# A change to a kernel

A Trainium2 kernel in raw Bass. Each change is traced through the code before it is run; then its result is given, and at the end why.

## The inputs

From the reference program:

~~~python
kernel_name = 'mk_early_fusion_d1_tok_img1024_r4_bdf444'
~~~

The reference program's inputs, by name, type and shape:

~~~text
x: float32 [64, 3, 84, 84]
txt: float32 [64, 77, 256]
L0_tok_pixel_masks: float32 [4, 1, 168, 168]
L0_tok_conv_w: float32 [256, 3, 14, 14]
L0_tok_class_emb: float32 [256]
L0_tok_la_ln_q_g: float32 [256]
L0_tok_la_ln_q_b: float32 [256]
L0_tok_la_wq: float32 [256, 256]
L0_tok_la_ln_kv_g: float32 [256]
L0_tok_la_ln_kv_b: float32 [256]
L0_tok_la_wkv: float32 [256, 512]
L0_tok_la_proj_w: float32 [256, 256]
L0_tok_la_proj_b: float32 [256]
L0_tok_ga_ln_q_g: float32 [256]
L0_tok_ga_ln_q_b: float32 [256]
L0_tok_ga_wq: float32 [256, 256]
L0_tok_ga_ln_kv_g: float32 [256]
L0_tok_ga_ln_kv_b: float32 [256]
L0_tok_ga_wkv: float32 [256, 512]
L0_tok_ga_proj_w: float32 [256, 256]
L0_tok_ga_proj_b: float32 [256]
L0_tok_mod_w: float32 [256, 256]
L0_tok_mod_b: float32 [256]
L0_attn_w_qkv: float32 [768, 256]
L0_attn_b_qkv: float32 [768]
L0_attn_w_out: float32 [256, 256]
L0_attn_b_out: float32 [256]
L0_ffn_w_gate: int32 [768, 256]
L0_ffn_w_up: int32 [768, 256]
L0_ffn_w_down: int32 [256, 768]
~~~

## The kernel

This version passes the check below. Parts that the changes do not touch are left out, as marked.

~~~python
import math
from contextlib import ExitStack
import concourse.bass as bass
from concourse import mybir
F32 = mybir.dt.float32
F32R = mybir.dt.float32r
I32 = mybir.dt.int32
ALU = mybir.AluOpType
ACT = mybir.ActivationFunctionType
AX = mybir.AxisListType
P = 128
C = 256
CK = C // P
B = 64
H8, DH = 8, 32
WIN = 9
NW = 4
RT = B * NW // P
NT = RT * WIN
KP, KN = 118, 5
PATCH = 3 * 14 * 14
KL = PATCH - KP * (KN - 1)
TOK_SCALE = C ** -0.5
LN_EPS = 1e-5
TXT = 77
S = NW + 1 + TXT
T = B * S
NH, HD = 16, 16
HID = 768
HK = HID // P
G = 8
NG = B // G
TG = G * S
HALF = TG // 2
SH = G // 2
ROWS = [0, 128, 256, 384, 512, TG - P]
NR = len(ROWS)
PAIR = 2 * S
SC = NH * S
VD = HD + 1
VS = 32
VW = (NH - 1) * VD + VS
COS_EPS = 1e-7
POWER = -3.2
HALF_PI = 1.5707963267948966
# ... lines 46 to 48 left out
SCALE_Q = 1.0 / 127.0
LN_EXP = "natural_log_exp_and_others"
SIG_ATAN = "sigmoid_and_others"
class Names:
    def __init__(self, nc, stack):
        self.nc, self.stack = nc, stack
    def sb(self, name, *shape, dt=F32):
        return self.stack.enter_context(self.nc.sbuf_tensor(name, [P, *shape], dt))
    def sem(self, name):
        return self.stack.enter_context(self.nc.semaphore(name))
class Weights:
    def __init__(self, mem):
# ... lines 61 to 70 left out
        self.gu_lo = mem.sb("w_gate_up_lo", CK, 2 * HID, dt=F32R)
        self.d = mem.sb("w_down", HK, C)
def tokenizer(nc, a, w, ps, h_all):
    with ExitStack() as stack:
# ... lines 75 to 79 left out
        gu_float = gu_int.bitcast(F32)
        d_int = ints[:, CK * 2 * HID:CK * 2 * HID + HK * C].rearrange("p (k n) -> p k n", k=HK)
        used = [CK * 2 * HID + HK * C]
        def late(*shape):
            n = math.prod(shape)
            view = patches[:].rearrange("p k n -> p (k n)")[:, used[0]:used[0] + n]
            used[0] += n
            assert used[0] <= KN * NT * P
            names = "abc"[:len(shape)]
            spec = f"p ({' '.join(names)}) -> p {' '.join(names)}"
            return view.rearrange(spec, **dict(zip(names[:-1], shape[:-1])))
# ... lines 91 to 162 left out
        def cols(bank, c, n):
            return ps[:, bank, c:c + n]
        @block.sync
        def _(sync):
            def patch_load(j):
                c0, c1 = j * WIN * P, (j + 1) * WIN * P
                sync.dma_start(patches[0:KP, 0:KN - 1, c0:c1],
                               a["patches"][0:KP * (KN - 1), c0:c1].rearrange("(k p) n -> p k n", p=KP)
                               ).then_inc(patches_loaded[j], 16)
                sync.dma_start(patches[0:KL, KN - 1, c0:c1], a["patches"][KP * (KN - 1):PATCH, c0:c1]
                               ).then_inc(patches_loaded[j], 16)
# ... lines 174 to 242 left out
            def rsqrt(dst, var, got, n, done):
                act.wait_ge(got, n)
                act.activation(dst, var, ACT.Ln, bias=LN_EPS).then_inc(act_step, 1)
                act_count[0] += 1
                act.wait_ge(act_step, act_count[0])
                act.activation(dst, dst, ACT.Exp, scale=-0.5).then_inc(done, 1)
            def evac_pe(t):
                act.wait_ge(conv_done, t + 1)
                act.activation(pe[:, t, :], cols(t % 4, 0, C), ACT.Copy).then_inc(pe_ready, 1)
            def evac_kv(t):
                act.wait_ge(kv_done, t + 1)
                act.activation(kv[:, t, :], cols(6 + t % 2, 0, 2 * C), ACT.Copy).then_inc(kv_ready, 1)
# ... lines 255 to 287 left out
        def _(dve):
            count = [0]
            def link(ins):
                count[0] += 1
                ins.then_inc(dve_step, 1)
                dve.wait_ge(dve_step, count[0])
            def step(ins):
                count[0] += 1
                ins.then_inc(dve_step, 1)
            def stats(st_, mv_, x, done):
                link(dve.bn_stats(st_, x))
                dve.bn_aggr(mv_, st_).then_inc(done, 1)
            def patch_stats(j):
                for t in range(j * WIN, (j + 1) * WIN):
                    dve.wait_ge(pe_ready, t + 1)
                    step(dve.bn_stats(st[:, t, :], pe[:, t, :]))
                dve.wait_ge(dve_step, count[0])
                for t in range(j * WIN, (j + 1) * WIN):
                    last = dve.bn_aggr(mv[:, t, :], st[:, t, :])
                    step(last) if t < (j + 1) * WIN - 1 else last.then_inc(mv_ready, 1)
            def patch_hats(j):
                dve.wait_ge(rstd_ready, j + 1)
                dve.wait_ge(mv_ready, j + 1)
                for t in range(j * WIN, (j + 1) * WIN):
                    dve.tensor_scalar(hat[:, t, :], pe[:, t, :], mv[:, t, 0:1], rstd[:, t:t + 1],
                                      ALU.subtract, ALU.mult).then_inc(hat_done, 1)
            def window_mean(j):
                link(dve.tensor_reduce(red[:, j, :], pe[:, j * WIN:(j + 1) * WIN, :].rearrange("p n c -> p c n"),
                                       AX.X, ALU.add))
                link(dve.tensor_scalar(red[:, j, :], red[:, j, :], 1.0 / WIN, None, ALU.mult))
                stats(rst[:, j, :], rmv[:, j, :], red[:, j, :], red_mv_ready)
            def gained(dst, bank, c0, gb):
                for c in range(CK):
                    ins = dve.tensor_scalar(dst[:, c, :], cols(bank, c0 + c * P, P), gains[:, gb, c:c + 1],
                                            gains[:, gb + 1, c:c + 1], ALU.mult, ALU.add)
                    if c < CK - 1:
                        step(ins)
                return ins
            def kvT_tile(t):
                dve.wait_ge(tr_done, t + 1)
                if t >= 4:
                    dve.wait_ge(kv_done, t - 3)
                gained(kvT[:, t % 4], 4 + t % 2, 0, 2).then_inc(kvT_ready, 1)
# ... lines 331 to 420 left out
        def _(pe_):
            def conv(t):
                pe_.wait_ge(patches_loaded[t // WIN], 32)
                if t >= 4:
                    pe_.wait_ge(pe_ready, t - 3)
                for k in range(KN):
                    kk = KP if k < KN - 1 else KL
                    last = pe_.matmul(cols(t % 4, 0, C), patches[0:kk, k, t * P:(t + 1) * P], conv_w[0:kk, k, :],
                                      start=(k == 0), stop=(k == KN - 1))
                last.then_inc(conv_done, 1)
            def transposes(bank, c0, src, done):
                for c in range(CK):
                    last = pe_.transpose(cols(bank, c0 + c * P, P), src[:, c * P:(c + 1) * P], w.ident[:])
                last.then_inc(done, 1)
            def tr(t):
                pe_.wait_ge(hat_done, t + 1)
                if t >= 2:
                    pe_.wait_ge(kvT_ready, t - 1)
                transposes(4 + t % 2, 0, hat[:, t, :], tr_done)
            def product(out, lhsT, rhs, done, bias=None, m=P):
                extra = [] if bias is None else bias
                for c in range(CK):
                    last = pe_.matmul(out, lhsT[:, c, :], rhs[:, c, :], start=(c == 0),
                                      stop=(c == CK - 1 and not extra))
                for n, r in enumerate(extra):
                    last = pe_.matmul(out, ones[0:1, 0:m], rows[0:1, r, :], start=False, stop=(n == len(extra) - 1))
                last.then_inc(done, 1)
            def kv_tile(t):
                pe_.wait_ge(kvT_ready, t + 1)
                if t >= 2:
                    pe_.wait_ge(kv_ready, t - 1)
                product(cols(6 + t % 2, 0, 2 * C), kvT[:, t % 4], wkv, kv_done)
# ... lines 453 to 513 left out
def transformer(nc, a, w, ps, h_all, out):
    with ExitStack() as stack:
        mem = Names(nc, stack)
        sb, sem = mem.sb, mem.sem
        h_in = sb("h_in", NR, C)
        h_bias = sb("h_bias", NR, C)
        h2 = sb("h2", NR, C)
        x1, x2 = h_in, h_in
        x1T = sb("x1T", CK, TG)
        x2T, x2T_lo = sb("x2T", CK, TG, dt=F32R), sb("x2T_lo", CK, TG, dt=F32R)
        stats = sb("stats", NR, 6)
        mv1, mv2 = sb("mv1", NR, 2), sb("mv2", NR, 2)
        rstd1, rstd2 = sb("rstd1", NR), sb("rstd2", NR)
        qT, qT_lo = sb("qT", CK, 2, TG, dt=F32R), sb("qT_lo", CK, 2, TG, dt=F32R)
        kT, kT_lo = sb("kT", CK, TG, dt=F32R), sb("kT_lo", CK, TG, dt=F32R)
        raw = sb("qk_raw", 3, HALF)
        sq = sb("sq", 2, HALF)
        inv = sb("inv_norm", 2, HALF)
        vw_all = sb("v_weighted", G, VW)
        vw = vw_all[:, :, 0:NH * VD].rearrange("p s (h d) -> p s h d", d=VD)
# ... lines 534 to 538 left out
        o = sb("o", 2, C)
        oT = sb("oT", CK, TG)
        hid = sb("hidden", HK, TG)
        sig = sb("sigmoid", 2, HALF)
        act_gate = sig
        h_loaded, hr_loaded = sem("h_loaded"), sem("hr_loaded")
        hb_ready = sem("hb_ready")
        mv1_ready, mv2_ready = sem("mv1_ready"), sem("mv2_ready")
        rstd1_ready, rstd2_ready = sem("rstd1_ready"), sem("rstd2_ready")
        x1_ready, x2_ready = sem("x1_ready"), sem("x2_ready")
        x1_tr, x2_tr = sem("x1_tr"), sem("x2_tr")
        x1T_ready, x2T_ready = sem("x1T_ready"), sem("x2T_ready")
        x2_high = sem("x2_high")
        v_done, v_ready = sem("v_done"), sem("v_ready")
        qk_done, sq_ready, raw_ready = sem("qk_done"), sem("sq_ready"), sem("raw_ready")
        n2_done, n2_ln, inv_ready = sem("n2_done"), sem("n2_ln"), sem("inv_ready")
        unit_ready, hi_ready = sem("unit_ready"), sem("hi_ready")
        q_lo_ready, k_lo_ready = sem("q_lo_ready"), sem("k_lo_ready")
        s_done, clip_ready = sem("s_done"), sem("clip_ready")
        ln_ready, x_ready = sem("ln_ready"), sem("x_ready")
        tanh_ready, atan_ready = sem("tanh_ready"), sem("atan_ready")
        ln_g, a_ready = sem("ln_g"), sem("a_ready")
        mass_ready, rm_ready, vw_ready = sem("mass_ready"), sem("rm_ready"), sem("vw_ready")
        pv_done, outT_ready, out_tr = sem("pv_done"), sem("outT_ready"), sem("out_tr")
        osum_ready, orec_ready, o_ready = sem("osum_ready"), sem("orec_ready"), sem("o_ready")
        pad_ready = sem("pad_ready")
        o_tr = sem("o_tr")
        oT_ready = sem("oT_ready")
        op_done, h2_ready = sem("op_done"), sem("h2_ready")
        gu_done, sig_ready = sem("gu_done"), sem("sig_ready")
        gate_ready, hid_ready = sem("gate_ready"), sem("hid_ready")
        down_done, y_ready = sem("down_done"), sem("y_ready")
        stored = sem("stored")
        rstd_ln = sem("rstd_ln")
        block = stack.enter_context(nc.Block())
        HV = G // 2
        UNITS = 2 * HK
        STEPS_AT = [[], [("logs", 0)], [("logs", 1)],
                    [("logs", 2), ("set", SIG_ATAN), ("tanh", 0)],
                    [("atan", 0), ("set", LN_EXP), ("logs", 3)],
                    [("ln", 0), ("logs", 4)], [("exp", 0), ("logs", 5)], [("logs", 6)]]
        ANGLES_AT = {-1: (1, "tanh"), 1: (2, "tanh"), 3: (3, "tanh"), 5: (1, "atan"), 7: (2, "atan"), 9: (3, "atan")}
        POWERS = [(1, "ln"), (1, "exp"), (2, "ln"), (3, "ln"), (2, "exp"), (3, "exp")]
        MASS_AT = {0: 1, 1: 2, 3: 3}
        X2_AT = 5
        OUT_ON_DVE = {0, 1}
        V_AT = {4: 0, 5: 1, 6: 2, 7: 3}
        DOWN_AT = {-1: (0,), 0: (1,), 1: (2,), 2: (3,), 3: (4,), 4: (5,)}
        JOBS = []
        for s in range(-1, G + 1):
            if 0 <= s < G:
                JOBS.append(("pv", s, 0, outT_ready, G, s))
                JOBS.append(("out", s, 0, o_ready, G, s))
            if s > 0:
                JOBS.append(("oT", s - 1, 0, oT_ready, G, s - 1))
            JOBS += [("down", t, -1, y_ready, NR, t) for t in DOWN_AT.get(s, ())]
            if s in V_AT:
                JOBS.append(("v", V_AT[s], 1, v_ready, 4, V_AT[s]))
        JOBS += [("x1T", n, 2, x1T_ready, 3, n) for n in range(3)]
        JOBS += [("qk", (kind, u), 2, raw_ready if kind == "proj" else n2_ln, 8, u) for kind, u in QK_ORDER]
        JOBS += [("x2T", n, 0, x2T_ready, 3, n) for n in range(3)]
        JOBS += [("gu", (kind, u), 0, gate_ready if kind == "gate" else hid_ready, UNITS, u)
                 for u in range(UNITS) for kind in ("gate", "up")]
        assert len(JOBS) % 4 == 0
        NUMBER = {(j[0], j[1]): n for n, j in enumerate(JOBS)}
        def claim(eng, it, before, now, stage, which):
            n = NUMBER[stage, which]
            bank, back, offs = 4 + n % 4, 0, now
            n -= 4
            while True:
                if n < 0:
                    if back:
                        return bank
                    n, back, offs = n + len(JOBS), 1, before
                _, _, off, read, per, i = JOBS[n]
                if off in offs:
                    eng.wait_ge(read, (it + off - back) * per + i + 1)
                    return bank
                n -= 4
        def bank(b, n, rows=P, c=0):
            return ps[0:rows, b, c:c + n]
        def iterate(eng, body):
            every = {-1, 0, 1, 2}
            body(-2, set(), {2})
            body(-1, {2}, {1, 2})
            body(0, {1, 2}, {0, 1, 2})
            with eng.Fori(1, NG - 2) as it:
                body(it, every, every)
            body(NG - 2, every, {-1, 0, 1})
            body(NG - 1, {-1, 0, 1}, {-1, 0})
            body(NG, {-1, 0}, {-1})
        def unit_place(u, q, k, e=0):
            f, hf = UNIT_OF[u]
            cols = slice(hf * HALF, (hf + 1) * HALF)
            return q[:, f, e, cols] if f < CK else k[:, f - CK, cols]
        @block.sync
        def _(sync):
            rows_in = h_all.rearrange("b s c -> (b s) c")
            rows_out = out.rearrange("b s c -> (b s) c")
            def part(rows, g):
                return rows[g * TG:(g + 1) * TG] if isinstance(g, int) else rows[bass.ds(g * TG, TG)]
            def load(dst, g, done):
                rows = part(rows_in, g)
                sync.dma_start(dst[:, 0:NR - 1, :],
                               rows[0:P * (NR - 1)].rearrange("(t p) c -> p t c", p=P)).then_inc(done, 16)
                sync.dma_start(dst[:, NR - 1, :], rows[TG - P:TG]).then_inc(done, 16)
            def body(it, before, now):
                if 2 in now:
                    if 2 in before:
                        sync.wait_ge(x1_tr, (it + 2) * 3)
                    if 0 in before:
                        sync.wait_ge(x2_tr, (it - 1) * 3 + 3)
                    load(h_in, it + 2, h_loaded)
                if -1 in now:
                    sync.wait_ge(y_ready, it * NR)
                    dst = part(rows_out, it - 1)
                    sync.dma_start(dst[0:P * (NR - 1)].rearrange("(t p) c -> p t c", p=P), h2[:, 0:NR - 1, :]
                                   ).then_inc(stored, 16)
                    rest = TG - P * (NR - 1)
                    sync.dma_start(dst[P * (NR - 1):TG], h2[P - rest:P, NR - 1, :]).then_inc(stored, 16)
                if 1 in now:
                    if 0 in now:
                        sync.wait_ge(h2_ready, (it + 1) * NR)
                    load(h_bias, it + 1, hr_loaded)
            iterate(sync, body)
            sync.wait_ge(stored, 32 * NG)
        @block.gpsimd
        def _(pool):
            pool.memset(vw_all[:, :, NH * VD:VW], 0.0).then_inc(pad_ready, 1)
            def scale_values(it, k):
                pool.wait_ge(rm_ready, it * HV + k + 1)
                for s in (2 * k, 2 * k + 1):
                    last = pool.tensor_tensor(vw[0:S, s, :, 0:HD], vw[0:S, s, :, 0:HD],
                                              vw[0:S, s, :, HD:VD].to_broadcast([S, NH, HD]), ALU.mult)
                last.then_inc(vw_ready, 1)
            def difference(g, s):
                pool.wait_ge(ln_ready, g * G + s + 1)
                pool.tensor_tensor(sc[0:S, s, :], lnp[0:S, s % 2, :], sc[0:S, s, :], ALU.subtract).then_inc(x_ready, 1)
            def add_bias(it):
                pool.wait_ge(hr_loaded, 32 * (it + 1))
                pool.tensor_tensor(h_bias[:], h_bias[:], w.out_bias[:].unsqueeze(1).to_broadcast([P, NR, C]), ALU.add
                                   ).then_inc(hb_ready, 1)
            def body(it, before, now):
                for s in range(G):
                    if 0 in now and s in MASS_AT:
                        scale_values(it, MASS_AT[s])
                    if 0 in now and s == 4:
                        add_bias(it)
                    if 1 in now and s:
                        difference(it + 1, s - 1)
                if 1 in now:
                    difference(it + 1, G - 1)
                for u in range(4, 8 if 2 in now else 0):
                    pool.wait_ge(hi_ready, (it + 2) * 8 + u + 1)
                    pool.tensor_tensor(unit_place(u, qT_lo, kT_lo), raw[:, u % 3, :], unit_place(u, qT, kT),
                                       ALU.subtract).then_inc(k_lo_ready, 1)
                if 1 in now:
                    scale_values(it + 1, 0)
            iterate(pool, body)
        @block.scalar
        def _(act):
            def rstd_order(it, which):
                if isinstance(it, int) and it < 0:
                    return it + 3
                if isinstance(it, int) and it > NG - 3:
                    return NG + it + 1
                return 2 * it + 2 + which
            def rstd(dst, mv, got, g, done, order):
                act.wait_ge(got, g + 1)
                act.activation(dst[:], mv[:, :, 1], ACT.Ln, bias=LN_EPS).then_inc(rstd_ln, 1)
                act.wait_ge(rstd_ln, order)
                act.activation(dst[:], dst[:], ACT.Exp, scale=-0.5).then_inc(done, 1)
            def logs(it, s):
                act.wait_ge(clip_ready, it * 2 * G + 2 * s + 2)
                if s >= 2:
                    act.wait_ge(x_ready, it * G + s - 1)
                act.activation(lnp[0:S, s % 2, :], sc[0:S, s, :], ACT.Ln, bias=1.0)
                act.activation(sc[0:S, s, :], sc[0:S, s, :], ACT.Ln, bias=1.0, scale=-1.0).then_inc(ln_ready, 1)
            def qk_raw(g, u):
                f, hf = UNIT_OF[u]
                b = 4 + NUMBER["qk", ("proj", u)] % 4
                act.wait_ge(qk_done, g * 8 + u + 1)
                if u >= 2:
                    act.wait_ge(n2_done, g * 8 + u - 1)
                act.activation(sq[:, u % 2, :], bank(b, HALF), ACT.Square, bias=w.q_bias[:, f:f + 1]
                               ).then_inc(sq_ready, 1)
                if u >= 3:
                    act.wait_ge(q_lo_ready if u < 7 else k_lo_ready, g * 4 + (u - 3) % 4 + 1)
                act.activation(raw[:, u % 3, :], bank(b, HALF), ACT.Identity, bias=w.q_bias[:, f:f + 1]
                               ).then_inc(raw_ready, 1)
            def qk_norm(g, u):
                b = 4 + NUMBER["qk", ("norm", u)] % 4
                act.wait_ge(n2_done, g * 8 + u + 1)
                if u >= 2:
                    act.wait_ge(unit_ready, g * 8 + u - 1)
                act.activation(inv[:, u % 2, :], bank(b, HALF), ACT.Ln, bias=N2_BIAS, scale=N2_SCALE
                               ).then_inc(n2_ln, 1)
                act.wait_ge(n2_ln, g * 8 + u + 1)
                act.activation(inv[:, u % 2, :], inv[:, u % 2, :], ACT.Exp, bias=N2_SHIFT, scale=-0.5
                               ).then_inc(inv_ready, 1)
            def two(k):
                return sc[0:S, 2 * k:2 * k + 2, :]
            def angle(g, k, step):
                if step == "tanh":
                    act.wait_ge(x_ready, g * G + 2 * k + 2)
                    act.activation(two(k), two(k), ACT.Tanh, scale=0.25).then_inc(tanh_ready, 1)
                else:
                    act.wait_ge(tanh_ready, g * HV + k + 1)
                    act.activation(two(k), two(k), ACT.Arctan).then_inc(atan_ready, 1)
            def sigmoid(g, u):
                b = 4 + NUMBER["gu", ("gate", u)] % 4
                act.wait_ge(gu_done, g * UNITS + u + 1)
                if u >= 2:
                    act.wait_ge(gate_ready, g * UNITS + u - 1)
                act.activation(sig[:, u % 2, :], bank(b, HALF), ACT.Sigmoid).then_inc(sig_ready, 1)
            def power(g, k, step):
                if step == "ln":
                    act.wait_ge(atan_ready, g * HV + k + 1)
                    act.activation(two(k), two(k), ACT.Ln, bias=1.0 + HALF_PI, scale=-2.0).then_inc(ln_g, 1)
                else:
                    act.wait_ge(ln_g, g * HV + k + 1)
                    act.activation(two(k), two(k), ACT.Exp, scale=POWER).then_inc(a_ready, 1)
            def out_turned(it, s):
                act.wait_ge(o_tr, it * G + s + 1)
                act.activation(oT[:, :, s * S:(s + 1) * S],
                               bank(4 + NUMBER["oT", s] % 4, CK * S).rearrange("p (c n) -> p c n", c=CK), ACT.Copy
                               ).then_inc(oT_ready, 1)
            def weighted_out(it, s):
                act.wait_ge(pv_done, it * G + s + 1)
                act.activation(outT[:, s % 2, :], bank(4 + NUMBER["pv", s] % 4, NH * S // 4), ACT.Copy
                               ).then_inc(outT_ready, 1)
            def body(it, before, now):
                if now == {2}:
                    act.preload_act_table_set(LN_EXP)
                for s in range(G):
                    if 0 in now and s not in OUT_ON_DVE:
                        weighted_out(it, s)
                    if s == 2 and 2 in now:
                        rstd(rstd1, mv1, mv1_ready, it + 2, rstd1_ready, rstd_order(it, 1))
                    for step, n in STEPS_AT[s] if 1 in now else ():
                        if step == "logs":
                            logs(it + 1, n)
                        elif step == "set":
                            act.preload_act_table_set(n)
                        elif step in ("tanh", "atan"):
                            angle(it + 1, n, step)
                        else:
                            power(it + 1, n, step)
                    if 0 in now and s:
                        out_turned(it, s - 1)
                if 1 in now:
                    logs(it + 1, G - 1)
                if 0 in now:
                    out_turned(it, G - 1)
                    if 2 not in now:
                        rstd(rstd2, mv2, mv2_ready, it, rstd2_ready, rstd_order(it, 2))
                for u in range(8 if 2 in now else 0):
                    qk_raw(it + 2, u)
                    if u:
                        qk_norm(it + 2, u - 1)
                    if u == X2_AT - 1 and 0 in now:
                        rstd(rstd2, mv2, mv2_ready, it, rstd2_ready, rstd_order(it, 2))
                if 2 in now:
                    qk_norm(it + 2, 7)
                if now & {0, 1}:
                    act.preload_act_table_set(SIG_ATAN)
                for u in range(-1, UNITS):
                    if u >= 0 and 0 in now:
                        sigmoid(it, u)
                    if 1 in now and u in ANGLES_AT:
                        angle(it + 1, *ANGLES_AT[u])
                if 1 in now:
                    act.preload_act_table_set(LN_EXP)
                    for k, step in POWERS:
                        power(it + 1, k, step)
            iterate(act, body)
        @block.vector
        def _(dve):
            def moments(h, mv, done):
                for t in range(NR):
                    last = dve.bn_stats(stats[:, t, :], h[:, t, :])
                dve.drain()
                for t in range(NR):
                    last = dve.bn_aggr(mv[:, t, :], stats[:, t, :])
                last.then_inc(done, 1)
            def moments1(g):
                dve.wait_ge(h_loaded, 32 * (g + 1))
                moments(h_in, mv1, mv1_ready)
            def moments2(g):
                dve.wait_ge(h2_ready, NR * (g + 1))
                moments(h2, mv2, mv2_ready)
            def turned2(g):
                for n in range(3):
                    b = 4 + NUMBER["x2T", n] % 4
                    if n < CK:
                        places = [(slice(0, 4 * P), bank(b, 4 * P), n)]
                    else:
                        tail = bank(b, 4 * P).rearrange("p (c n) -> p c n", c=CK)
                        rest = TG - 5 * P
# ... lines 838 to 847 left out
            def normalise(x, h, mv, rs, mv_got, rs_got, g, done):
                dve.wait_ge(mv_got, g + 1)
                dve.wait_ge(rs_got, g + 1)
                for t in range(NR):
                    dve.tensor_scalar(x[:, t, :], h[:, t, :], mv[:, t, 0:1], rs[:, t:t + 1],
                                      ALU.subtract, ALU.mult).then_inc(done, 1)
            def turned(xT, stage, tr, ready, g):
                for n in range(3):
                    b = 4 + NUMBER[stage, n] % 4
                    dve.wait_ge(tr, g * 3 + n + 1)
                    if n < CK:
                        dve.tensor_copy(xT[:, n, 0:4 * P], bank(b, 4 * P)).then_inc(ready, 1)
                    else:
                        tail = bank(b, 4 * P).rearrange("p (c n) -> p c n", c=CK)
                        rest = TG - 5 * P
                        dve.tensor_copy(xT[:, :, 4 * P:5 * P], tail[:, :, 0:P])
                        dve.tensor_copy(xT[:, :, 5 * P:TG], tail[:, :, 2 * P - rest:2 * P]).then_inc(ready, 1)
            def values(it, k):
                b = 4 + NUMBER["v", k] % 4
                dve.wait_ge(v_done, it * 4 + k + 1)
                for i in range(2):
                    last = dve.tensor_tensor(vw[0:S, 2 * k + i, :, 0:HD],
                                             bank(b, C, S, i * C).rearrange("p (h d) -> p h d", d=HD),
                                             w.v_bias[0:S].rearrange("p (h d) -> p h d", d=HD), ALU.add)
                last.then_inc(v_ready, 1)
            def clip(g, s, q):
                dve.wait_ge(s_done, g * 2 * G + 2 * s + q + 1)
                dve.tensor_scalar(sc[0:S, s, 4 * PAIR * q:4 * PAIR * (q + 1)].rearrange("p (b n) -> p b n", b=2),
                                  ps[0:S, 2 * q:2 * q + 2, 0:2 * PAIR], -1.0 + COS_EPS, 1.0 - COS_EPS,
                                  ALU.max, ALU.min).then_inc(clip_ready, 1)
            def qk_unit(g, u):
                dve.wait_ge(inv_ready, g * 8 + u + 1)
                dve.wait_ge(raw_ready, g * 8 + u + 1)
                dve.scalar_tensor_tensor(out=raw[:, u % 3, :], in0=inv[:, u % 2, :], scalar=1e12,
                                         in1=raw[:, u % 3, :], op0=ALU.min, op1=ALU.mult).then_inc(unit_ready, 1)
            def qk_high(g, u):
                dve.wait_ge(unit_ready, g * 8 + u + 1)
                if u < 4:
                    for e in range(2):
                        last = dve.tensor_scalar(unit_place(u, qT, kT, e), raw[:, u % 3, :], w.head_row[:, e:e + 1],
                                                 None, ALU.mult)
                else:
                    last = dve.tensor_copy(unit_place(u, qT, kT), raw[:, u % 3, :])
                last.then_inc(hi_ready, 1)
            def q_low(g, u):
                dve.wait_ge(hi_ready, g * 8 + u + 1)
                for e in range(2):
                    last = dve.scalar_tensor_tensor(
                        out=unit_place(u, qT_lo, kT_lo, e), in0=raw[:, u % 3, :], scalar=w.head_row[:, e:e + 1],
                        in1=unit_place(u, qT, kT, e), op0=ALU.mult, op1=ALU.subtract)
                last.then_inc(q_lo_ready, 1)
            def mlp_unit(g, u):
                j, hf = u % HK, u // HK
                dve.wait_ge(sig_ready, g * UNITS + u + 1)
                dve.tensor_tensor(act_gate[:, u % 2, :], bank(4 + NUMBER["gu", ("gate", u)] % 4, HALF),
                                  sig[:, u % 2, :], ALU.mult).then_inc(gate_ready, 1)
                dve.wait_ge(gate_ready, g * UNITS + u + 1)
                dve.tensor_tensor(hid[:, j, hf * HALF:(hf + 1) * HALF],
                                  bank(4 + NUMBER["gu", ("up", u)] % 4, HALF), act_gate[:, u % 2, :], ALU.mult
                                  ).then_inc(hid_ready, 1)
            def result(g, t):
                dve.wait_ge(down_done, g * NR + t + 1)
                dve.tensor_tensor(h2[:, t, :], bank(4 + NUMBER["down", t] % 4, C), h2[:, t, :], ALU.add
                                  ).then_inc(y_ready, 1)
            def key_mass(it, k):
                dve.wait_ge(a_ready, it * HV + k + 1)
                dve.wait_ge(v_ready, it * 4 + k + 1)
                dve.tensor_reduce(mass[0:S, k % 2, :], sc[0:S, 2 * k:2 * k + 2, :].rearrange("p s (h q) -> p (s h) q", q=S),
                                  AX.X, ALU.add).then_inc(mass_ready, 1)
                dve.wait_ge(mass_ready, it * HV + k + 1)
                dve.reciprocal(vw[0:S, 2 * k:2 * k + 2, :, HD], mass[0:S, k % 2, :].rearrange("p (s h) -> p s h", h=NH)
                               ).then_inc(rm_ready, 1)
            def weighted_out(it, s):
                dve.wait_ge(pv_done, it * G + s + 1)
                dve.tensor_copy(outT[:, s % 2, :], bank(4 + NUMBER["pv", s] % 4, NH * S // 4)).then_inc(outT_ready, 1)
            def head_out(it, s):
                pv = bank(4 + NUMBER["out", s] % 4, NH * VS, S).rearrange("p (h d) -> p h d", d=VS)
                dve.wait_ge(out_tr, it * G + s + 1)
                dve.tensor_scalar(osum[0:S, s % 2, :], pv[:, :, HD], 1e-12, None, ALU.max).then_inc(osum_ready, 1)
                dve.wait_ge(osum_ready, it * G + s + 1)
                dve.reciprocal(osum[0:S, s % 2, :], osum[0:S, s % 2, :]).then_inc(orec_ready, 1)
                dve.wait_ge(orec_ready, it * G + s + 1)
                if s >= 2:
                    dve.wait_ge(o_tr, it * G + s - 1)
                dve.tensor_tensor(o[0:S, s % 2, :].rearrange("p (h d) -> p h d", d=HD), pv[:, :, 0:HD],
                                  osum[0:S, s % 2, :].unsqueeze(2).to_broadcast([S, NH, HD]), ALU.mult
                                  ).then_inc(o_ready, 1)
            def residual(it, t, before):
                dve.wait_ge(op_done, it * NR + t + 1)
                if t == 0:
                    dve.wait_ge(hb_ready, it + 1)
                    if 0 in before:
                        dve.wait_ge(stored, 32 * it)
                dve.tensor_tensor(h2[:, t, :], bank(t % 4, C), h_bias[:, t, :], ALU.add).then_inc(h2_ready, 1)
            def body(it, before, now):
                out_, score, proj = 0 in now, 1 in now, 2 in now
                down = -1 in now
                for t in DOWN_AT[-1] if down else ():
                    result(it - 1, t)
                if proj:
                    if not out_:
                        moments1(it + 2)
                for s in range(G):
                    if out_ and s in OUT_ON_DVE:
                        weighted_out(it, s)
                    if score:
                        clip(it + 1, s, 0)
                    if out_:
                        head_out(it, s)
                    if score:
                        clip(it + 1, s, 1)
                    if out_ and s in MASS_AT:
                        key_mass(it, MASS_AT[s])
                    for t in DOWN_AT.get(s, ()) if down else ():
                        result(it - 1, t)
                    if score and s in V_AT:
                        values(it + 1, V_AT[s])
                    if proj and out_ and s == 1:
                        moments1(it + 2)
                    if proj and s == 6:
                        normalise(x1, h_in, mv1, rstd1, mv1_ready, rstd1_ready, it + 2, x1_ready)
                if out_:
                    for t in range(NR):
                        residual(it, t, before)
                if proj:
                    turned(x1T, "x1T", x1_tr, x1T_ready, it + 2)
                if out_:
                    moments2(it)
                    if not proj:
                        normalise(x2, h2, mv2, rstd2, mv2_ready, rstd2_ready, it, x2_ready)
                if proj:
                    for u in range(8):
                        if out_ and u == X2_AT:
                            normalise(x2, h2, mv2, rstd2, mv2_ready, rstd2_ready, it, x2_ready)
                        qk_unit(it + 2, u)
                        qk_high(it + 2, u)
                        if u < 4:
                            q_low(it + 2, u)
                if out_:
                    turned2(it)
                if score:
                    key_mass(it + 1, 0)
                if out_:
                    for u in range(UNITS):
                        mlp_unit(it, u)
            iterate(dve, body)
        @block.tensor
        def _(pe):
            def values(it, k, before, now):
                b = claim(pe, it, before, now, "v", k)
                if k == 0:
                    pe.wait_ge(x1T_ready, 3 * (it + 2))
                for i in range(2):
                    c0 = (2 * k + i) * S
                    for c in range(CK):
                        last = pe.matmul(bank(b, C, S, i * C), x1T[:, c, c0:c0 + S], w.v[:, c, :],
                                         start=(c == 0), stop=(c == CK - 1))
                last.then_inc(v_done, 1)
            def scores(it, s, q, before):
                g = it + 1
                if s == 0 and q == 0:
                    pe.wait_ge(hi_ready, 8 * (g + 1))
                    pe.wait_ge(q_lo_ready, 4 * (g + 1))
                    pe.wait_ge(k_lo_ready, 4 * (g + 1))
                    if 0 in before:
                        pe.wait_ge(h2_ready, it * NR)
                if s:
                    pe.wait_ge(clip_ready, g * 2 * G + 2 * (s - 1) + q + 1)
                at = slice(s * S, (s + 1) * S)
                for r in (2 * q, 2 * q + 1):
                    rows = slice(32 * r, 32 * r + 32)
                    for c in range(CK):
                        for n, (k_, q_) in enumerate(((kT, qT), (kT, qT_lo), (kT_lo, qT))):
                            last = pe.matmul(bank(r, PAIR, S, c * PAIR), k_[rows, c, at], q_[rows, c, :, at],
                                             start=(n == 0), stop=(n == 2))
                last.then_inc(s_done, 1)
            def turn(it, x, ready, stage, tr, g, before, now):
                for n in range(3):
                    b = claim(pe, it, before, now, stage, n)
                    if n == 0:
                        pe.wait_ge(ready, g * NR + 4)
                    if n == 2:
                        pe.wait_ge(ready, g * NR + NR)
                    parts = [(t, n) for t in range(4)] if n < CK else [(t, c) for c in range(CK) for t in (4, 5)]
                    for i, (t, c) in enumerate(parts):
                        last = pe.transpose(bank(b, P, P, i * P), x[:, t, c * P:(c + 1) * P], w.ident[:])
                    last.then_inc(tr, 1)
            def qk(it, before, now):
                g = it + 2
                pe.wait_ge(x1T_ready, 3 * g + 2)
                for kind, u in QK_ORDER:
                    b = claim(pe, it, before, now, "qk", (kind, u))
                    f, hf = UNIT_OF[u]
                    if (kind, u) == ("proj", 1):
                        pe.wait_ge(x1T_ready, 3 * (g + 1))
                    if kind == "proj":
                        for c in range(CK):
                            last = pe.matmul(bank(b, HALF), w.qk[:, c, f * P:(f + 1) * P],
                                             x1T[:, c, hf * HALF:(hf + 1) * HALF], start=(c == 0), stop=(c == CK - 1))
                        last.then_inc(qk_done, 1)
                    else:
                        pe.wait_ge(sq_ready, g * 8 + u + 1)
                        pe.matmul(bank(b, HALF), w.head_sum[:], sq[:, u % 2, :], start=True, stop=True
                                  ).then_inc(n2_done, 1)
            def gate_up(it, u, before, now):
                j, hf = u % HK, u // HK
                if j == 0:
                    pe.wait_ge(x2T_ready, 3 * it + 2 + hf)
                for i, kind in enumerate(("gate", "up")):
                    b = claim(pe, it, before, now, "gu", (kind, u))
                    feats, toks = slice(i * HID + j * P, i * HID + (j + 1) * P), slice(hf * HALF, (hf + 1) * HALF)
                    terms = [(w_, x_, c) for c in range(CK) for w_, x_ in ((w.gu, x2T), (w.gu_lo, x2T), (w.gu, x2T_lo))]
                    for n, (w_, x_, c) in enumerate(terms):
                        last = pe.matmul(bank(b, HALF), w_[:, c, feats], x_[:, c, toks],
                                         start=(n == 0), stop=(n == len(terms) - 1))
                last.then_inc(gu_done, 1)
            def down(it, t, before, now):
                b = claim(pe, it, before, now, "down", t)
                if t == 0:
                    pe.wait_ge(hid_ready, UNITS * (it - 1) + HK)
                elif t == HALF // P:
                    pe.wait_ge(hid_ready, UNITS * it)
                for k in range(HK):
                    last = pe.matmul(bank(b, C), hid[:, k, ROWS[t]:ROWS[t] + P], w.d[:, k, :],
                                     start=(k == 0), stop=(k == HK - 1))
                last.then_inc(down_done, 1)
            def weighted(it, s, before, now):
                b = claim(pe, it, before, now, "pv", s)
                if s == 0 and isinstance(it, int) and it == 0:
                    pe.wait_ge(pad_ready, 1)
                if s % 2 == 0:
                    pe.wait_ge(vw_ready, it * HV + s // 2 + 1)
                for h in range(NH):
                    i = h % 4
                    last = pe.matmul(ps[VS * i:VS * (i + 1), b, (h // 4) * S:(h // 4 + 1) * S],
                                     vw_all[0:S, s, h * VD:h * VD + VS], sc[0:S, s, h * S:(h + 1) * S],
                                     start=True, stop=True)
                last.then_inc(pv_done, 1)
            def turn_back(it, s, before, now):
                b = claim(pe, it, before, now, "out", s)
                pe.wait_ge(outT_ready, it * G + s + 1)
                for n in range(NH // 4):
                    last = pe.transpose(bank(b, P, S, n * P), outT[:, s % 2, n * S:(n + 1) * S], w.ident[:])
                last.then_inc(out_tr, 1)
            def turn_o(it, s, before, now):
                b = claim(pe, it, before, now, "oT", s)
                pe.wait_ge(o_ready, it * G + s + 1)
                for c in range(CK):
                    last = pe.transpose(bank(b, S, P, c * S), o[0:S, s % 2, c * P:(c + 1) * P],
                                        w.ident[0:S, 0:S])
                last.then_inc(o_tr, 1)
            def project(it, t, now):
                pe.wait_ge(oT_ready, it * G + -(-(ROWS[t] + P) // S))
                if t >= 4:
                    pe.wait_ge(h2_ready, it * NR + t - 3)
                elif t == 0 and 1 in now:
                    pe.wait_ge(clip_ready, (it + 2) * 2 * G)
                for c in range(CK):
                    last = pe.matmul(bank(t % 4, C), oT[:, c, ROWS[t]:ROWS[t] + P], w.out[:, c, :],
                                     start=(c == 0), stop=(c == CK - 1))
                last.then_inc(op_done, 1)
            def body(it, before, now):
                for s in range(-1, G):
                    if s >= 0 and 0 in now:
                        weighted(it, s, before, now)
                    if s >= 0 and 1 in now:
                        scores(it, s, 0, before)
                    if s >= 0 and 0 in now:
                        turn_back(it, s, before, now)
                        if s:
                            turn_o(it, s - 1, before, now)
                    if s >= 0 and 1 in now:
                        scores(it, s, 1, before)
                    for t in DOWN_AT.get(s, ()) if -1 in now else ():
                        down(it, t, before, now)
                    if s in V_AT and 1 in now:
                        values(it, V_AT[s], before, now)
                if 0 in now:
                    turn_o(it, G - 1, before, now)
                    for t in range(NR):
                        project(it, t, now)
                if 2 in now:
                    turn(it, x1, x1_ready, "x1T", x1_tr, it + 2, before, now)
                    qk(it, before, now)
                if 0 in now:
                    turn(it, x2, x2_ready, "x2T", x2_tr, it, before, now)
                    for u in range(UNITS):
                        gate_up(it, u, before, now)
            iterate(pe, body)
UNIT_OF = [(f, hf) for f in range(2 * CK) for hf in range(2)]
QK_ORDER = [("proj", 0)] + [x for u in range(1, 8) for x in (("proj", u), ("norm", u - 1))] + [("norm", 7)]
def program(nc, a, out):
    h_all = nc.dram_tensor("tokens", [B, S, C], F32).ap()
    with ExitStack() as stack:
        mem = Names(nc, stack)
        w = Weights(mem)
        ps = stack.enter_context(nc.psum_tensor("ps", [P, 8, 512], F32))
        tokenizer(nc, a, w, ps, h_all)
        transformer(nc, a, w, ps, h_all, out)
def kernel(**inputs):
    import concourse.bacc as bacc
    import numpy as np
    from concourse.bass_utils import run_bass_kernel_spmd
    x = {n.removeprefix("L0_").removeprefix("tok_").removeprefix("attn_").removeprefix("ffn_"): np.asarray(v)
         for n, v in inputs.items()}
    order = [c * 8 + 2 * r + e for r in range(4) for c in range(CK) for e in range(2)]
    feats = np.array([h * HD + d for h in order for d in range(HD)])
    px = x["x"].reshape(B, 3, 2, 3, 14, 2, 3, 14).transpose(1, 4, 7, 2, 3, 6, 5, 0)
    data = {
        "patches": px.reshape(PATCH, NT * P),
        "conv_w": x["conv_w"].reshape(C, PATCH).T,
        "txt": x["txt"],
        "w_qk": x["w_qkv"][0:2 * C].T, "b_qk": x["b_qkv"][0:2 * C].reshape(2 * CK, P).T,
        "w_v": x["w_qkv"][2 * C:][feats].T, "b_v": x["b_qkv"][2 * C:][feats],
        "w_out": x["w_out"][:, feats].T, "b_out": x["b_out"],
        "w_gate": x["w_gate"].T, "w_up": x["w_up"].T, "w_down": x["w_down"].T,
        "ident": np.eye(P, dtype=np.float32),
        "pick": np.tile(np.eye(B, dtype=np.float32), (2, 1)),
        "head_sum": np.kron(np.eye(P // HD, dtype=np.float32), np.ones((HD, HD), np.float32)),
        "head_row": np.repeat(np.tile(np.eye(2, dtype=np.float32), (P // HD // 2, 1)), HD, axis=0),
    }
    gains = [x[f"{part}_ln_{side}_{kind}"] for part in ("la", "ga") for side in ("q", "kv") for kind in ("g", "b")]
    data["gains"] = np.stack(gains).reshape(8, CK, P).transpose(2, 0, 1)
    data["rows"] = np.stack([x["la_proj_b"], x["mod_b"], x["ga_proj_b"], x["class_emb"]])[None]
# ... lines 1172 to 1175 left out
    for n, v in data.items():
        v = np.ascontiguousarray(v)
        arrays["in_" + n] = v
        aps[n] = nc.dram_tensor("in_" + n, v.shape, mybir.dt.from_np(v.dtype), kind="ExternalInput").ap()
    out = nc.dram_tensor("out", [B, S, C], F32, kind="ExternalOutput").ap()
# ... lines 1181 to 1184 left out
~~~

## The check

Each version is built for the chip and then run in the instruction-level simulator with its race detector on. The run must end, and the outputs must be finite and agree with the reference within bounds. A version can fail by a data race, a semaphore race, a deadlock, NaN or inf, wrong values, a read of memory that it has not written, or a refusal by the build. The simulator fills memory that was never written with NaN and refuses most reads of bytes that still belong to an earlier tile. The race detector takes semaphore waits and drains, with what follows from them, as order. Queue order serves between TensorE's matmuls and transposes, except in the row-tile case below; on another engine it does not order a compute instruction's write after an earlier compute instruction's read, whatever the distance. It also counts as data races, when nothing orders them, two engines on one PSUM bank and 32-partition quadrant, reads included; two matmuls from different row tiles of one tiling mode into one bank and quadrant; and two Pool instructions in which different Q7 cores both read or both write the same 16 partitions, the cores being counted from each operand's start partition. A wait on an engine's compute instruction covers its earlier compute instructions. Most reads of SBUF or PSUM bytes last written under another tensor's name are refused, padding included.

## Change 1, to the kernel above

~~~diff
--- before.py
+++ after.py
@@ -582,18 +582,26 @@
         MASS_AT = {0: 1, 1: 2, 3: 3}
         X2_AT = 5
         OUT_ON_DVE = {0, 1}
-        V_AT = {4: 0, 5: 1, 6: 2, 7: 3}
-        DOWN_AT = {-1: (0,), 0: (1,), 1: (2,), 2: (3,), 3: (4,), 4: (5,)}
+        FILL = {(-1, 1): [("down", 0, 0)], (0, 0): [("down", 0, 1)], (0, 1): [("down", 1, 0)], (1, 0): [("down", 1, 1)],
+                (1, 1): [("down", 2, 0)], (2, 0): [("down", 2, 1)], (2, 1): [("v", 0, 1)], (3, 0): [("down", 3, 0)],
+                (3, 1): [("down", 3, 1)], (4, 0): [("down", 4, 0)], (4, 1): [("down", 4, 1)], (5, 0): [("v", 1, 1)],
+                (5, 1): [("down", 5, 0)], (6, 0): [("down", 5, 1)], (6, 1): [("v", 2, 1)], (7, 1): [("v", 3, 1)]}
         JOBS = []
-        for s in range(-1, G + 1):
-            if 0 <= s < G:
-                JOBS.append(("pv", s, 0, outT_ready, G, s))
-                JOBS.append(("out", s, 0, o_ready, G, s))
-            if s > 0:
+        def fill_jobs(s, q):
+            for kind, i, half in FILL.get((s, q), ()):
+                if kind == "down" and half == 0:
+                    JOBS.append(("down", i, -1, y_ready, NR, i))
+                elif kind == "v":
+                    JOBS.append(("v", i, 1, v_ready, 4, i))
+        fill_jobs(-1, 1)
+        for s in range(G):
+            JOBS.append(("pv", s, 0, outT_ready, G, s))
+            fill_jobs(s, 0)
+            JOBS.append(("out", s, 0, o_ready, G, s))
+            if s:
                 JOBS.append(("oT", s - 1, 0, oT_ready, G, s - 1))
-            JOBS += [("down", t, -1, y_ready, NR, t) for t in DOWN_AT.get(s, ())]
-            if s in V_AT:
-                JOBS.append(("v", V_AT[s], 1, v_ready, 4, V_AT[s]))
+            fill_jobs(s, 1)
+        JOBS.append(("oT", G - 1, 0, oT_ready, G, G - 1))
         JOBS += [("x1T", n, 2, x1T_ready, 3, n) for n in range(3)]
         JOBS += [("qk", (kind, u), 2, raw_ready if kind == "proj" else n2_ln, 8, u) for kind, u in QK_ORDER]
         JOBS += [("x2T", n, 0, x2T_ready, 3, n) for n in range(3)]
@@ -942,8 +950,12 @@
             def body(it, before, now):
                 out_, score, proj = 0 in now, 1 in now, 2 in now
                 down = -1 in now
-                for t in DOWN_AT[-1] if down else ():
-                    result(it - 1, t)
+                def filled(s, q):
+                    for kind, i, half in FILL.get((s, q), ()):
+                        if kind == "down" and half and down:
+                            result(it - 1, i)
+                        elif kind == "v" and score:
+                            values(it + 1, i)
                 if proj:
                     if not out_:
                         moments1(it + 2)
@@ -952,16 +964,14 @@
                         weighted_out(it, s)
                     if score:
                         clip(it + 1, s, 0)
+                    filled(s, 0)
                     if out_:
                         head_out(it, s)
                     if score:
                         clip(it + 1, s, 1)
                     if out_ and s in MASS_AT:
                         key_mass(it, MASS_AT[s])
-                    for t in DOWN_AT.get(s, ()) if down else ():
-                        result(it - 1, t)
-                    if score and s in V_AT:
-                        values(it + 1, V_AT[s])
+                    filled(s, 1)
                     if proj and out_ and s == 1:
                         moments1(it + 2)
                     if proj and s == 6:
@@ -1061,16 +1071,17 @@
                         last = pe.matmul(bank(b, HALF), w_[:, c, feats], x_[:, c, toks],
                                          start=(n == 0), stop=(n == len(terms) - 1))
                 last.then_inc(gu_done, 1)
-            def down(it, t, before, now):
-                b = claim(pe, it, before, now, "down", t)
-                if t == 0:
+            def down(it, t, half, before, now):
+                b = claim(pe, it, before, now, "down", t) if half == 0 else 4 + NUMBER["down", t] % 4
+                if t == 0 and half == 0:
                     pe.wait_ge(hid_ready, UNITS * (it - 1) + HK)
-                elif t == HALF // P:
+                elif t == HALF // P and half == 0:
                     pe.wait_ge(hid_ready, UNITS * it)
-                for k in range(HK):
+                for k in range(half * HK // 2, (half + 1) * HK // 2):
                     last = pe.matmul(bank(b, C), hid[:, k, ROWS[t]:ROWS[t] + P], w.d[:, k, :],
                                      start=(k == 0), stop=(k == HK - 1))
-                last.then_inc(down_done, 1)
+                if half:
+                    last.then_inc(down_done, 1)
             def weighted(it, s, before, now):
                 b = claim(pe, it, before, now, "pv", s)
                 if s == 0 and isinstance(it, int) and it == 0:
@@ -1107,21 +1118,26 @@
                                      start=(c == 0), stop=(c == CK - 1))
                 last.then_inc(op_done, 1)
             def body(it, before, now):
-                for s in range(-1, G):
-                    if s >= 0 and 0 in now:
+                def fill(s, q):
+                    for kind, i, half in FILL.get((s, q), ()):
+                        if kind == "down" and -1 in now:
+                            down(it, i, half, before, now)
+                        elif kind == "v" and 1 in now:
+                            values(it, i, before, now)
+                fill(-1, 1)
+                for s in range(G):
+                    if 0 in now:
                         weighted(it, s, before, now)
-                    if s >= 0 and 1 in now:
+                    if 1 in now:
                         scores(it, s, 0, before)
-                    if s >= 0 and 0 in now:
+                    fill(s, 0)
+                    if 0 in now:
                         turn_back(it, s, before, now)
                         if s:
                             turn_o(it, s - 1, before, now)
-                    if s >= 0 and 1 in now:
+                    if 1 in now:
                         scores(it, s, 1, before)
-                    for t in DOWN_AT.get(s, ()) if -1 in now else ():
-                        down(it, t, before, now)
-                    if s in V_AT and 1 in now:
-                        values(it, V_AT[s], before, now)
+                    fill(s, 1)
                 if 0 in now:
                     turn_o(it, G - 1, before, now)
                     for t in range(NR):
~~~

### Trace

1. The hunks, in order.
 - Hunk 1: `V_AT` and `DOWN_AT` give way to `FILL`, and `JOBS` is rebuilt. This sets bank numbers 4 to 7 and the pairing inside `claim`.
 - Hunk 2: the DVE `body` gains `filled(s, q)`, which calls `result` on half 1 and `values`.
 - Hunk 3: `filled(s, 0)` goes between `clip(…, 0)` and `head_out`; `filled(s, 1)` goes after `key_mass`. This touches h2, vw, `y_ready` and `v_ready`.
 - Hunk 4: the PE `down` is split into halves of k, with `down_done` on half 1 only.
 - Hunk 5: the PE `body` calls `fill` at (-1,1), (s,0) and (s,1).

2. `JOBS` numbers, worked by hand.
 - 0 down0; 1 pv0, 2 out0, 3 down1; 4 pv1, 5 out1, 6 oT0, 7 down2.
 - 8 pv2, 9 out2, 10 oT1, 11 v0; 12 pv3, 13 down3, 14 out3, 15 oT2.
 - 16 pv4, 17 down4, 18 out4, 19 oT3; 20 pv5, 21 v1, 22 out5, 23 oT4, 24 down5.
 - 25 pv6, 26 out6, 27 oT5, 28 v2; 29 pv7, 30 out7, 31 oT6, 32 v3; 33 oT7.
 - Then x1T 34-36, qk 37-52, x2T 53-55 and gu 56-79.
 The total is 80, so `assert len(JOBS) % 4 == 0` holds, and the numbers from x1T on match the old ones.

3. Does the PE issue jobs in that order? Its body runs `weighted`, `scores 0`, `fill(s, 0)`, `turn_back`, `turn_o(s-1)`, `scores 1`, `fill(s, 1)`, and after the loop `turn_o(G - 1)`. The list appends pv, `fill_jobs(s, 0)`, out, oT, `fill_jobs(s, 1)`, then oT7. Half 1 adds no job and does not claim. The two orders agree for every s.

4. Can another job take a bank while a down is half done? This needs four jobs between the halves. Between them lie: down0 pv0; down1 pv1; down2 pv2; down3 out3 and oT2; down4 out4 and oT3; down5 pv6. At most two jobs intervene, so none shares the bank. `scores` writes banks 0 to 3 only.

5. Does the sum survive the split? Half 0 runs `range(0, 3)` with `start` at k=0, and half 1 runs `range(3, 6)` with `stop` at k=5. The Trainium skill's PSUM page says a starting matmul clears the bits of its own bank over the quadrants written, so pv, out, oT and score starts in other banks leave these bits alone. Half 1 finds them set and adds. All six products are taken once, at `4 + NUMBER["down", t] % 4`, the bank the claim returned.

6. `down_done` rises once per t, on half 1, and `result` waits for `g * NR + t + 1`. A wait there covers half 0 too. `hid_ready` is awaited at half 0 of t=0 (units 0 to 5, tokens 0 to 327; t=1 ends at 255) and at half 0 of t=2 (all units). Half 1 follows on the same queue and needs no more.

7. Do the claims close a cycle with the DVE's new order? Steady step:
 - pv1 (4) waits on down0: `result` 0 is at DVE (0,0), ahead of `weighted_out(1)`; PE half 1 is at (0,0), ahead of pv1.
 - down2 (7) waits on down1: `result` 1 at (1,0), its half 1 at PE (1,0).
 - v0 (11) waits on down2: `result` 2 at (2,0).
 - down3 (13) waits on out2: `head_out(2)`.
 - oT2 (15) waits on v0: `values` at (2,1).
 - down4 (17) waits on down3: `result` at (3,1).
 - v1 (21) waits on down4: `result` at (4,1).
 - down5 (24) waits on pv5, read by ACT.
 - pv6 (25) waits on v1: `values` at (5,0).
 - v2 (28) waits on down5: `result` at (6,0).
 - v3 (32) waits on v2: `values` at (6,1).
 - x1T2 (36) waits on v3: `values` at (7,1).
 Each needed read stands earlier in the reader's queue than anything dependent on the waiting job. On the DVE, `result` at (s,0) follows `clip(s, 0)`, and the PE issues half 1 right after `scores(s, 0)`, whose `clip_ready` wait concerns s-1. No ring is found.

8. Do the ACT and Pool streams fit? ACT at s=6 waits for pv6, which needs `values` 1 at DVE (5,0); the DVE gets there after `clip(5, 0)`, needing only PE work. `rstd1` at ACT s=2 waits on `moments1`, still at DVE s=1. Pool's `scale_values(it, 3)` waits on `key_mass(it, 3)` at DVE s=3, before PE's `weighted(6)`. These waits resolve.

9. Edge steps.
 - At it=-1, `now` is {1, 2}: v0 skips 7 and 3 to the previous step and lands on qk 51, as 2 is in `before`; v3 pairs with v2.
 - At it=0, pv1 skips down0 and lands on qk 52.
 - At it=NG only down runs: down0 pairs with 76, down1 with 79, down2 with down1, down3 with 77, down4 with down3, down5 with down0. DVE `filled` calls `result` under `down` alone, in t order 0 to 5.

10. Does v0, moved from s=4 to (2,1), overwrite live vw data? `values(it+1, 0)` writes slots 0 and 1, read by pv0 and pv1 of group it. The DVE waits on `v_done`, whose matmul sits behind `weighted(0)` to `weighted(2)` on the PE, and the PE's matmuls complete in program order. v1 at (5,0) writes slots 2 and 3, last read at s=3; v2 at (6,1) writes 4 and 5, last read at s=5; v3 writes 6 and 7 after `weighted(7)`. Pool's earlier scaling of the same slots is ordered through `vw_ready` into pv. The reads `x1T[:, c, c0:c0 + S]` belong to group it+1, whose `x1T_ready` count 3*(it+2) was met a step earlier; `turned` rewrites x1T only after the DVE has passed `v_done`.

11. `key_mass(it, 3)` at s=3 waits for `v_ready` it*4+4, although the count may already be it*4+5. Only the DVE raises `v_ready`, in order, so the threshold keeps its meaning. It writes slots 6 and 7, not v0's.

12. h2 and hid after the delay of down5 to (6,0): sync waits `y_ready, it * NR`, stores, and `residual` at t=0 waits `stored, 32 * it`, after the s loop. The h_bias load behind it serves group it+1, while `add_bias(it)` uses one loaded a step earlier. `result` writes h2 after `down_done`, which descends through gate_up and the x2 transposes from `normalise`'s reads. `mlp_unit` writes hid after `sig_ready`, from a gate_up queued behind every down. Ordered.

13. Unprinted lines inside `turned2` do not bear on the moved code as far as the print shows. The riskiest access is half 1 adding into a bank left open across other jobs; `b = claim(…) if half == 0 else 4 + NUMBER["down", t] % 4` together with at most two intervening jobs closes it. Next is v0's early vw write, closed by `dve.wait_ge(v_done, it * 4 + k + 1)`. No fault was met, so the forecast is that the version passes.

Verdict before the run: it passes the check (chance of passing: 91 in 100).

### Result

The version passed the check.

## Why change 1 passed

A near version deadlocked:

~~~text
DeadlockException: Deadlock detected!
simulate(): machine quiescent with 44 timeline(s) still parked — deadlock:
  core 0 I-1095: parked on SemWait { wait: SyncWait { sync_type: semaphore, id: 199, ant_name: Some("ln_ready"), wait_mode: sem_ge_reg, wait_value: None, wait_reg: Some("Pool_tmp_1092") }, receive_overhead_ns: 35 }
  core 0 I-1698: parked on SemWait { wait: SyncWait { sync_type: semaphore, id: 208, ant_name: Some("pv_done"), wait_mode: sem_ge_reg, wait_value: None, wait_reg: Some("Activation_tmp_1695") }, receive_overhead_ns: 8 }
[cut]
~~~

From that version to this one:

~~~diff
--- before.py
+++ after.py
@@ -585,5 +585,5 @@
         FILL = {(-1, 1): [("down", 0, 0)], (0, 0): [("down", 0, 1)], (0, 1): [("down", 1, 0)], (1, 0): [("down", 1, 1)],
                 (1, 1): [("down", 2, 0)], (2, 0): [("down", 2, 1)], (2, 1): [("v", 0, 1)], (3, 0): [("down", 3, 0)],
-                (3, 1): [("down", 3, 1)], (4, 0): [("down", 4, 0)], (4, 1): [("v", 1, 1)], (5, 0): [("down", 4, 1)],
+                (3, 1): [("down", 3, 1)], (4, 0): [("down", 4, 0)], (4, 1): [("down", 4, 1)], (5, 0): [("v", 1, 1)],
                 (5, 1): [("down", 5, 0)], (6, 0): [("down", 5, 1)], (6, 1): [("v", 2, 1)], (7, 1): [("v", 3, 1)]}
         JOBS = []
~~~

The order could most easily have broken where a bank claim waits on a down whose second half the PE has yet to issue. `claim` makes a job wait until the job four earlier on its bank has been read. For a down that read is `y_ready`, raised by `result` only after `down_done`, which rises `if half:`.

In the near version v1 stood at (4,1), so v1 was job 20 and pv5 job 21, paired with down4 (17). The PE issues `weighted(5)` before `fill(5, 0)`, where `("down", 4, 1)` stood. So pv5 waited for `y_ready` of a down whose second half lay behind it in the same queue.

Here `(4, 1): [("down", 4, 1)], (5, 0): [("v", 1, 1)]` puts half 1 ahead of `weighted(5)`. It also makes pv5 job 20, paired with pv4, and v1 job 21, paired with down4, both of whose halves the PE has issued by then.

The printed message shows ACT parked on `pv_done` and Pool on `ln_ready`, both with register thresholds, as in the loop from 1, the first step with downs. Likely these are `weighted_out(it, 5)` and the `difference` behind the logs ACT then never reached. The PE's own wait is not among the printed lines. The rule is in the code: a queue cannot pass a wait that its own later instruction must satisfy.

On a chip. No chip run of this version is shown, and a pass in the simulator leaves that open.

The trace in hindsight. The forecast was right. Step 7 decided it: "v1 (21) waits on down4: `result` at (4,1)", with half 1 ahead of pv5. Step 4's count of at most two jobs between halves recounts correctly: one, one, one, two, two, one.

Step 8 is false in "after `clip(5, 0)`, needing only PE work": the PE reaches `scores(5, 0)` only after `turn_back(4)`, which waits for `outT_ready` from ACT's `weighted_out(4)`. That wait still resolves, since ACT issues it before s=6.

The result settles, for the simulator, the early vw writes of step 10 and the split sum of step 5.

To carry over. When a job is split into parts placed at different points of one queue, and later jobs on its bank wait for its reader, renumber the jobs and check that the last part is issued before the first job whose claim waits on it.
